# Four Mamba layers over prefixed sequences, then cross-attention and an MLP

A Trainium2 kernel in raw Bass, and a series of changes to it. Each change is traced through the code, then its result is given.

`mamba_layers` walks through 16 units, one per layer and batch entry, and each unit has 16 steps, one per scan state. The tensor engine issues projection chunks, spreads B and C rows into `bc_ps` and adds the finished states up in `y_ps`; the scalar engine copies PSUM out and computes the decays in `dA`. The vector engine does the norms, the convolution and the softplus series, and GPSIMD multiplies states by C, gates and adds the residual. While unit i runs, `PLAN` places the chunks of unit i + 1 and the `op` chunks of unit i - 1 in its steps, and a prologue does the former work for unit 0. Counting semaphores order the engines: a chunk's reader waits for `made`, the next writer of its bank waits for `emptied`.

## The inputs

The reference program's inputs, by name, type and shape:

~~~text
x: float32 [4, 512, 256]
ctx_768: float32 [4, 64, 192]
L0_xattn_pre_w1: float32 [192, 256]
L0_xattn_pre_w2: float32 [256, 256]
L0_xattn_norm_w: float32 [4, 256]
L0_xattn_in_proj_w: float32 [4, 1024, 256]
L0_xattn_conv_w: float32 [4, 512, 4]
L0_xattn_conv_b: float32 [4, 512]
L0_xattn_x_proj_w: float32 [4, 48, 512]
L0_xattn_dt_proj_w: float32 [4, 512, 16]
L0_xattn_dt_proj_b: float32 [4, 512]
L0_xattn_A_log: float32 [4, 512, 16]
L0_xattn_D_param: float32 [4, 512]
L0_xattn_out_proj_w: float32 [4, 256, 512]
L0_xattn_final_norm_w: float32 [256]
L1_xattn_ln1_w: float32 [256]
L1_xattn_ln1_b: float32 [256]
L1_xattn_ln2_w: float32 [192]
L1_xattn_ln2_b: float32 [192]
L1_xattn_ln3_w: float32 [256]
L1_xattn_ln3_b: float32 [256]
L1_xattn_Wq: float32 [256, 256]
L1_xattn_Wkv: float32 [192, 512]
L1_xattn_Wproj: float32 [256, 256]
L1_xattn_bproj: float32 [256]
L1_xattn_W1: float32 [256, 1024]
L1_xattn_b1: float32 [1024]
L1_xattn_W2: float32 [1024, 256]
L1_xattn_b2: float32 [256]
~~~

## The kernel

This version passes the check below. Parts that the changes do not touch are left out, as marked.

~~~python
from contextlib import ExitStack
import concourse.bass as bass
from concourse import mybir
F32 = mybir.dt.float32
BF16 = mybir.dt.bfloat16
U32 = mybir.dt.uint32
ALU = mybir.AluOpType
ACT = mybir.ActivationFunctionType
AX_X = mybir.AxisListType.X
P = 128
B = 4
S = 512
PRE = 64
T = PRE + S
HALF = T // 2
D = 256
KD = D // P
DC = 192
KC = 2
PC = DC // KC
DI = 2 * D
ET = DI // P
NS = 16
R = D // 16
NX = R + 2 * NS
TAPS = 4
L = 4
UNITS = L * B
W = ET * T
BANK = 512
EPS = 1e-5
SMALL = 2.0 ** -6
HEADS = 16
HD = D // HEADS
GH = 8
HID = 4 * D
KH = HID // P
LN_EXP = "natural_log_exp_and_others"
SLOTS = 4
def mamba_xattn_kernel(nc, xT, ctxT, pre_w1, pre_w2, norm_w, in_w, conv_w, conv_b, x_w, dt_w, dt_b,
                       a_log, d_skip, out_w, fin_w, ln1, ln2, ln3, wq, wkv, wproj, bproj, w1, b1, w2, b2,
                       outT):
    with ExitStack() as top:
        def sb(name, shape, dt=F32, ctx=top):
            return ctx.enter_context(nc.sbuf_tensor(name, shape, dt))
        def sem(name):
            return top.enter_context(nc.semaphore(name))
# ... lines 48 to 54 left out
def mamba_layers(nc, top, h, ones, ident, xT, ctxT, pre_w1, pre_w2, norm_w, in_w, conv_w, conv_b,
                 x_w, dt_w, dt_b, a_log, d_skip, out_w):
    with ExitStack() as ctx:
        def sb(name, shape, dt=F32):
            return ctx.enter_context(nc.sbuf_tensor(name, shape, dt))
        def psum(name, shape):
            return ctx.enter_context(nc.psum_tensor(name, shape, F32))
        def sem(name):
            return top.enter_context(nc.semaphore(name))
# ... lines 64 to 67 left out
        NPA = ET * TAPS + ET + ET + KD
# ... lines 69 to 132 left out
        xp_mm = sem("xp_mm")
        xdbl_ok = sem("xdbl_ok")
        part_op = sem("part_op")
        dt_mm = sem("dt_mm")
# ... lines 137 to 145 left out
        dbu_ok = sem("dbu_ok")
        scanned = sem("scanned")
        c_mul = sem("c_mul")
        y_mm = sem("y_mm")
        y_out = sem("y_out")
        y_skip = sem("y_skip")
        gated = sem("gated")
        op_mm = sem("op_mm")
        op_out = sem("op_out")
        res_ok = sem("res_ok")
        SP_ACT, SER, PART = 6, 10, 5
        PLAN = ((0, None, (0,)), (0, "ss", (0, 1)), (2, "xi", (0, 1, 2)), (3, "xi", (3, 4)), (4, "xi", (5,)), (4, "op", (0,)),
                (5, "xi", (6,)), (5, "op", (1,)), (6, "xi", (7,)), (6, "op", (2,)), (7, "z", (0,)), (7, "op", (3,)),
                (8, "z", (1, 2, 3)), (9, "z", (4, 5)), (9, "xp", (0,)), (10, "xp", (1,)), (10, "dt", (0, 1)),
                (11, "dt", (2, 3)), (11, "z", (6,)), (12, "dt", (4, 5)), (13, "z", (7,)), (13, "dt", (6, 7)))
        plan = [[(kind, c) if kind else None for at, kind, cs in PLAN if at == n for c in cs] for n in range(NS)]
        KINDS = {"ss": (ss_mm, ln_ms, 2), "xi": (xi_mm, xraw_ok, 2 * ET), "z": (z_mm, z_copied, 2 * ET),
                 "xp": (xp_mm, xdbl_ok, 2), "dt": (dt_mm, dtx_ok, 2 * ET), "op": (op_mm, op_out, 2 * KD)}
        DA_SLOT = [n % 3 for n in range(NS - 1)] + [1]
        DA_PREV = [max(m for m in range(-NS, n) if DA_SLOT[m % NS] == DA_SLOT[n]) for n in range(NS)]
        DECAYS = [(1,), (2, 3)] + [(n + 2,) for n in range(2, NS - 2)] + [(), (NS,)]
        CONVS = (3, 4, 6, 7)
        LAG = 2
        hs = lambda half: slice(HALF * half, HALF * half + HALF)
        def chunks(i, ahead):
            has_op = not (isinstance(i, int) and i < 1)
            return [[m if m and (has_op if m[0] == "op" else ahead) else None for m in step] for step in plan]
        def of_unit(i, m):
            return i - 1 if m[0] == "op" else i + 1
        def made(i, m):
            return KINDS[m[0]][0], KINDS[m[0]][2] * of_unit(i, m) + m[1] + 1
        def emptied(i, m):
            return KINDS[m[0]][1], KINDS[m[0]][2] * of_unit(i, m) + m[1] + 1
        def over_units(eng, unit):
            unit(0, 0, True)
            with eng.Fori(0, (UNITS - 2) // 2) as j:
                unit(2 * j + 1, 1, True)
                unit(2 * j + 2, 0, True)
            unit(UNITS - 1, (UNITS - 1) % 2, False)
        block = ctx.enter_context(nc.Block())
        @block.sync
        def _(sp):
            sp.dma_start(cT, ctxT.rearrange("(k p) t -> p k t", p=PC)).then_inc(pre_in, 16)
            sp.dma_start(pw1, pre_w1.rearrange("(k p) d -> p k d", p=PC)).then_inc(pre_in, 16)
            sp.dma_start(pw2, pre_w2.rearrange("(k p) d -> p k d", p=P)).then_inc(pre_in, 16)
            o = 0
            for src, n in ((conv_w, ET * TAPS), (conv_b, ET), (dt_b, ET), (norm_w, KD)):
                sp.dma_start(par_all[:, :, o:o + n], src.rearrange("p (l e) -> p l e", l=L)).then_inc(par_in, 16)
                o += n
            sp.dma_start(h[:, 0, :, PRE:T], xT[0:P].rearrange("p (b t) -> p b t", b=B)).then_inc(x_in, 16)
            sp.dma_start(h[:, 1, :, PRE:T], xT[P:D].rearrange("p (b t) -> p b t", b=B)).then_inc(x_in, 16)
            def load_a(l):
                sp.dma_start(w_in[:], in_w[l].rearrange("(k p) e -> p k e", p=P)).then_inc(wA_in, 16)
                sp.dma_start(w_x[:], x_w[l].rearrange("(k p) e -> p k e", p=P)).then_inc(wA_in, 16)
                sp.dma_start(w_dt[2 * NS:NX, :], dt_w[l]).then_inc(wA_in, 16)
            def load_o(l):
                sp.dma_start(w_out[:], out_w[l].rearrange("(k p) e -> p k e", p=P)).then_inc(wO_in, 16)
# ... lines 203 to 213 left out
        def _(pool):
# ... lines 215 to 224 left out
            def gate(m, p):
                pool.wait_ge(y_skip, m + 1)
                pool.wait_ge(sz_ok, m + 1)
                nc.gpsimd.tensor_tensor(xc[p][:], dt[p][:], sz[p][:], ALU.mult).then_inc(gated, 1)
            def residual(m, p):
                pool.wait_ge(op_out, 2 * KD * (m + 1))
                t = h[:, :, m % B, :]
                nc.gpsimd.tensor_tensor(t, t, dt[p][:, 0:KD, :], ALU.add).then_inc(res_ok, 1)
            def scaled_input(k, p, g):
                e = slice(2 * g, 2 * g + 2)
                pool.wait_ge(sp_op, 2 * k + g + 1)
                nc.gpsimd.tensor_tensor(u[p][:, e, :], dt[p][:, e, :], xc[p][:, e, :],
                                        ALU.mult).then_inc(u_ok, 1)
            def unit(i, p, ahead):
                q = 1 - p
                before = not (isinstance(i, int) and i == 0)
                for n in range(NS):
                    s = n % SLOTS
                    if ahead and n in (14, 15):
                        scaled_input(i + 1, q, n - 14)
                    pool.wait_ge(c_ok, NS * i + n + 1)
                    pool.wait_ge(scanned, NS * i + n + 1)
                    nc.gpsimd.tensor_tensor(st[s][:], st[s][:], Cs[s][:].unsqueeze(1).broadcast_to([P, ET, T]),
                                            ALU.mult).then_inc(c_mul, 1)
                    if before and n == 3:
                        gate(i - 1, q)
                    if before and n == 9:
                        residual(i - 1, q)
            scaled_input(0, 0, 0)
            scaled_input(0, 0, 1)
            over_units(pool, unit)
            last = UNITS - 1
            gate(last, last % 2)
            residual(last, last % 2)
        @block.tensor
        def _(pe):
            def chunk(i, q, m, before):
                kind, c = m
                half, et = c % 2, c // 2
                o = pj_ps[:, 0:HALF]
                if before:
                    pe.wait_ge(*emptied(*before))
                if kind == "ss":
                    if c == 0:
                        pe.wait_ge(squares, i + 2)
                    pairs = [(ones[:], sq[:, kd, hs(half)]) for kd in range(KD)]
                elif kind in ("xi", "z"):
                    if m == ("xi", 0):
                        pe.wait_ge(xn_ok, i + 2)
                        pe.wait_ge(wA_in, 48 * ((i + 1) // B + 1))
                    col = (et + (ET if kind == "z" else 0)) * P
                    pairs = [(w_in[:, kd, col:col + P], xn[:, kd, hs(half)]) for kd in range(KD)]
                elif kind == "xp":
                    if c == 0:
                        pe.wait_ge(xc_ok, i + 2)
                    o = pj_ps[0:NX, 0:HALF]
                    pairs = [(w_x[:, e, :], xc[q][:, e, hs(half)]) for e in range(ET)]
                elif kind == "dt":
                    pairs = [(w_dt[2 * NS:NX, et * P:et * P + P], xdbl[2 * NS:NX, hs(half)])]
                elif kind == "op":
                    if c == 0:
                        pe.wait_ge(gated, i)
                        pe.wait_ge(wO_in, 16 * ((i - 1) // B + 1))
                    pairs = [(w_out[:, e, et * P:et * P + P], xc[q][:, e, hs(half)]) for e in range(ET)]
                for n, (lhsT, rhs) in enumerate(pairs):
                    mm = nc.tensor.matmul(o, lhsT, rhs, start=n == 0, stop=n == len(pairs) - 1)
                mm.then_inc(KINDS[kind][0], 1)
            def with_before(i, ahead):
                before = (i - 1, ("dt", 2 * ET - 1)) if not (isinstance(i, int) and i < 0) else None
                out = []
                for step in chunks(i, ahead):
                    out.append([])
                    for m in step:
                        out[-1].append(m and (m, before))
                        before = (i, m) if m else before
                return out
            def spread(i, p, n, which):
                if which == 0:
                    if n == 0:
                        pe.wait_ge(part_op, PART * (i + 1))
                    if not (isinstance(i, int) and i == 0 and n == 0):
                        pe.wait_ge(c_ok, NS * i + n)
                else:
                    pe.wait_ge(b_ok, NS * i + n + 1)
                row = which * NS + n
                for half in range(2):
                    mm = nc.tensor.matmul(bc_ps[:, half, 0:HALF], pick[:, row:row + 1].broadcast_to([96, P]),
                                          bcs[p][:, hs(half)], start=True, stop=True)
                mm.then_inc(bc_mm, 1)
            def state_sum(i, n, cs):
                if n == 0 and 0 in cs:
                    if not (isinstance(i, int) and i == 0):
                        pe.wait_ge(y_out, i)
                if 0 in cs:
                    pe.wait_ge(c_mul, NS * i + n + 1)
                s = st[n % SLOTS][:].rearrange("p e t -> p (e t)")
                for c in cs:
                    lo, hi = c * BANK, min(W, (c + 1) * BANK)
                    mm = nc.tensor.matmul(y_ps[:, lo:hi], ident[:], s[:, lo:hi], start=n == 0, stop=n == NS - 1)
                if 4 in cs:
                    mm.then_inc(y_mm, 1)
            def unit(i, p, ahead):
                q = 1 - p
                steps = with_before(i, ahead)
                for n in range(NS):
                    todo = [(lambda m=m: chunk(i, q, *m)) if m else (lambda: None) for m in steps[n]]
                    todo += [lambda: None] * (3 - len(todo))
                    go = n < NS - 1 or ahead
                    nxt = (i, p, n + 1) if n < NS - 1 else (i + 1, q, 0)
                    old = (i, n - LAG) if n >= LAG else (i - 1, n - LAG + NS)
                    have = n >= LAG or not (isinstance(i, int) and i == 0)
                    todo[0]()
                    if go:
                        spread(*nxt, 1)
                    if have:
                        state_sum(*old, (0, 1, 2))
                    todo[1]()
                    if have:
                        state_sum(*old, (3, 4))
                    if n < NS - 2 or ahead:
                        spread(*((i, p, n + 2) if n < NS - 2 else (i + 1, q, n + 2 - NS)), 0)
                    todo[2]()
            pe.wait_ge(pre_in, 48)
            for m in range(KD):
                for k in range(KC):
                    mm = nc.tensor.matmul(y_ps[:, m * BANK:m * BANK + B * PRE], pw1[:, k, m * P:m * P + P],
                                          cT[:, k, :], start=k == 0, stop=k == KC - 1)
                mm.then_inc(pre_mm, 1)
            pe.wait_ge(pre_act, KD)
            for m in range(KD):
                for k in range(KD):
                    mm = nc.tensor.matmul(y_ps[:, (2 + m) * BANK:(2 + m) * BANK + B * PRE],
                                          pw2[:, k, m * P:m * P + P], p1[:, k, :],
                                          start=k == 0, stop=k == KD - 1)
                mm.then_inc(pre_mm, 1)
            pe.wait_ge(zeroed, 5)
            pe.wait_ge(consts, 6)
            for step in with_before(-1, True):
                for m in step:
                    if m:
                        chunk(-1, 0, *m)
            spread(0, 0, 0, 0)
            spread(0, 0, 0, 1)
            spread(0, 0, 1, 0)
            over_units(pe, unit)
            for n in range(NS - LAG, NS):
                state_sum(UNITS - 1, n, range(5))
            for c in range(2 * KD):
                chunk(UNITS, (UNITS - 1) % 2, ("op", c),
                      (UNITS, ("op", c - 1)) if c else (UNITS - 1, ("op", 2 * KD - 1)))
        @block.scalar
        def _(act):
            def take_chunk(i, q, m):
                kind, c = m
                half, et = c % 2, c // 2
                k = i + 1
                src = pj_ps[:, 0:HALF]
                func, bias = ACT.Copy, 0.0
                act.wait_ge(*made(i, m))
                if kind == "ss":
                    if c == 0 and not (isinstance(k, int) and k == 0):
                        act.wait_ge(xn_ok, k)
                    dst, func, bias = rstd[:, hs(half)], ACT.Ln, eps[:, 0:1]
                elif kind == "xi":
                    dst = xraw[et][:, hs(half)]
                elif kind == "z":
                    if c == 0 and not (isinstance(k, int) and k < 2):
                        act.wait_ge(gated, k - 1)
                    dst = sz[q][:, et, hs(half)]
                elif kind == "xp":
                    if c == 0 and not (isinstance(k, int) and k == 0):
                        act.wait_ge(part_op, PART * k)
                        act.wait_ge(dt_mm, 2 * ET * k)
                    src, dst = pj_ps[0:NX, 0:HALF], xdbl[:, hs(half)]
                elif kind == "dt":
                    if c == 0:
                        act.wait_ge(xc_ok, k + 1)
                    dst, func, bias = u[q][:, et, hs(half)], ACT.Identity, dtb(et)
                elif kind == "op":
                    dst = dt[q][:, et, hs(half)]
                nc.scalar.activation(dst, src, func, bias=bias).then_inc(KINDS[kind][1], 1)
            def take_y(m, p):
                act.wait_ge(y_mm, NS * (m + 1))
                act.wait_ge(dA_ok, NS * (m + 1))
                nc.scalar.activation(dt[p][:].rearrange("p e t -> p (e t)"), y_ps[:, 0:W],
                                     ACT.Copy).then_inc(y_out, 1)
            def square(k, bsel):
                if not (isinstance(k, int) and k < 2):
                    act.wait_ge(scanned, NS * (k - 2) + 6)
                if not (isinstance(k, int) and k == 0):
                    act.wait_ge(sp_op, 2 * k)
                nc.scalar.activation(sq, h[:, :, bsel, :], ACT.Square).then_inc(squares, 1)
            def finish_rstd(k):
                act.wait_ge(ln_ms, 2 * k + 2)
                nc.scalar.activation(rstd[:], rstd[:], ACT.Exp, scale=-0.5).then_inc(rstd_ok, 1)
            def silu_z(k, p):
                act.wait_ge(z_copied, 2 * ET * k + 2 * ET)
                nc.scalar.activation(sz[p][:], sz[p][:], ACT.Silu).then_inc(sz_ok, 1)
                nc.scalar.preload_act_table_set(LN_EXP)
            def silu_xc(k, p):
                act.wait_ge(conv_op, TAPS * ET * (k + 1))
                if not (isinstance(k, int) and k < 2):
                    act.wait_ge(op_mm, 2 * KD * (k - 1))
                nc.scalar.activation(xc[p][:], u[p][:], ACT.Silu).then_inc(xc_ok, 1)
                nc.scalar.preload_act_table_set(LN_EXP)
            def softplus(k, p, g):
                e = slice(2 * g, 2 * g + 2)
                act.wait_ge(dtx_ok, 2 * ET * k + ET * (g + 1))
                if g == 1:
                    act.wait_ge(z_mm, 2 * ET * (k + 1))
                else:
                    if not (isinstance(k, int) and k < 2):
                        act.wait_ge(res_ok, k - 1)
                nc.scalar.activation(wexp[:, e, :], u[p][:, e, :], ACT.Abs).then_inc(sp_act, 1)
                act.wait_ge(sp_act, SP_ACT * k + 3 * g + 1)
                nc.scalar.activation(wexp[:, e, :], wexp[:, e, :], ACT.Exp, scale=-1.0).then_inc(sp_act, 1)
                act.wait_ge(sp_act, SP_ACT * k + 3 * g + 2)
                nc.scalar.activation(dt[p][:, e, :], wexp[:, e, :], ACT.Ln, bias=1.0).then_inc(sp_act, 1)
            def decay(i, p, n, ets):
                if 0 in ets:
                    if n == 0:
                        act.wait_ge(sp_op, 2 * (i + 1))
                        if not (isinstance(i, int) and i == 0):
                            act.wait_ge(dA_ok, NS * i)
                        layer = i // B
                        nc.scalar.activation(nega[:], nega_all[:, layer, :], ACT.Copy).then_inc(nega_cur, 1)
                        act.wait_ge(nega_cur, i + 1)
                    if not (isinstance(i, int) and i == 0 and DA_PREV[n] < 0):
                        act.wait_ge(scanned, NS * i + DA_PREV[n] + 1)
                for et in ets:
                    a = nc.scalar.activation(dA[DA_SLOT[n]][:, et, 1:T], dt[p][:, et, 1:T], ACT.Exp,
                                             scale=nega[:, et * NS + n:et * NS + n + 1])
                if ET - 1 in ets:
                    a.then_inc(dA_ok, 1)
            def take_row(i, n, which):
                act.wait_ge(bc_mm, 2 * (NS * i + n) + which + 1)
                if which == 0:
                    if not (isinstance(i, int) and i == 0 and n < 2):
                        act.wait_ge(dbu_ok, NS * i + n - 1)
                    dst, ok = Bs[n % 2], b_ok
                else:
                    if not (isinstance(i, int) and i == 0 and n < SLOTS):
                        act.wait_ge(c_mul, NS * i + n - SLOTS + 1)
                    dst, ok = Cs[n % SLOTS], c_ok
                nc.scalar.activation(dst[:].rearrange("p (a c) -> p a c", a=2), bc_ps[:, :, 0:HALF],
                                     ACT.Copy).then_inc(ok, 1)
            def after_step(k, p, n):
                if n == 0:
                    finish_rstd(k)
                elif n == 8:
                    silu_xc(k, p)
                elif n == 11:
                    softplus(k, p, 0)
                elif n == 13:
                    softplus(k, p, 1)
                elif n == 14:
                    silu_z(k, p)
            def unit(i, p, ahead):
                q = 1 - p
                steps = chunks(i, ahead)
                for n in range(NS):
                    nxt = (i, p, n + 1) if n < NS - 1 else (i + 1, q, 0)
                    go = n < NS - 1 or ahead
                    if n == 0 and ahead:
                        square(i + 1, (i + 1) % B)
                    todo = [(lambda m=m: take_chunk(i, q, m)) if m else (lambda: None) for m in steps[n]]
                    todo += [lambda: None] * (3 - len(todo))
                    if n == LAG and not (isinstance(i, int) and i == 0):
                        take_y(i - 1, q)
                    ahd = [(i, p, m) if m < NS else (i + 1, q, 0) for m in DECAYS[n] if m < NS or ahead]
                    for m in ahd[:1]:
                        decay(*m, (0,))
                    todo[0]()
                    if go:
                        take_row(nxt[0], nxt[2], 1)
                    for m in ahd[:1]:
                        decay(*m, (1, 2))
                    todo[1]()
                    for m in ahd[:1]:
                        decay(*m, (3,))
                    if n < NS - 2 or ahead:
                        take_row(*((i, n + 2) if n < NS - 2 else (i + 1, n + 2 - NS)), 0)
                    todo[2]()
                    for m in ahd[1:]:
                        decay(*m, range(ET))
                    if ahead:
                        after_step(i + 1, q, n)
            for m in range(KD):
                act.wait_ge(pre_mm, m + 1)
                nc.scalar.activation(p1[:, m, :], y_ps[:, m * BANK:m * BANK + B * PRE],
                                     ACT.Silu).then_inc(pre_act, 1)
            nc.scalar.preload_act_table_set(LN_EXP)
            act.wait_ge(par_in, 96)
            nc.scalar.activation(nega_all[:], nega_all[:], ACT.Exp).then_inc(a_exp, 1)
            act.wait_ge(h_pre, KD)
            act.wait_ge(x_in, 32)
            act.wait_ge(zeroed, 5)
            square(0, 0)
            for n, step in enumerate(chunks(-1, True)):
                for m in step:
                    if m:
                        take_chunk(-1, 0, m)
                after_step(0, 0, n)
            act.wait_ge(a_neg, 1)
            take_row(0, 0, 0)
            decay(0, 0, 0, (0, 1, 2, 3))
            take_row(0, 0, 1)
            take_row(0, 1, 0)
            over_units(act, unit)
            take_y(UNITS - 1, (UNITS - 1) % 2)
            for c in range(2 * KD):
                take_chunk(UNITS, (UNITS - 1) % 2, ("op", c))
        @block.vector
        def _(dve):
            def copy_params(k):
                if not (isinstance(k, int) and k == 0):
                    dve.wait_ge(dtx_ok, 2 * ET * k)
                nc.vector.tensor_copy(par[:], par_all[:, k // B, :]).then_inc(par_cur, 1)
                dve.wait_ge(par_cur, k + 1)
            def norm(k):
                dve.wait_ge(rstd_ok, k + 1)
                for kd in range(KD):
                    a = nc.vector.scalar_tensor_tensor(out=xn[:, kd, :], in0=h[:, kd, k % B, :], scalar=nw(kd),
                                                       in1=rstd[:], op0=ALU.mult, op1=ALU.mult)
                a.then_inc(xn_ok, 1)
            def skip(m, p):
                dve.wait_ge(y_out, m + 1)
                for et in range(ET):
                    a = nc.vector.scalar_tensor_tensor(out=dt[p][:, et, :], in0=xc[p][:, et, :],
                                                       scalar=dskip[:, m // B, et:et + 1],
                                                       in1=dt[p][:, et, :], op0=ALU.mult, op1=ALU.add)
                a.then_inc(y_skip, 1)
            def conv(k, p, et):
                if et == 0 and not (isinstance(k, int) and k < 2):
                    dve.wait_ge(dbu_ok, NS * (k - 1))
                dve.wait_ge(xraw_ok, 2 * (ET * k + et) + 2)
# ... lines 561 to 569 left out
            def split(k, p):
                n = 2 * NS
                dve.wait_ge(xdbl_ok, 2 * k + 2)
                if not (isinstance(k, int) and k < 2):
                    dve.wait_ge(c_ok, NS * (k - 1))
                part = [bcs[p][n * j:n * j + n, :] for j in range(3)]
                src = xdbl[0:n, :]
                for j in range(3):
                    nc.vector.tensor_copy(part[j], src).then_inc(part_op, 1)
                    dve.wait_ge(part_op, PART * k + 2 * j + 1)
                    if j < 2:
                        nc.vector.tensor_tensor(rest, src, part[j], ALU.subtract).then_inc(part_op, 1)
                        dve.wait_ge(part_op, PART * k + 2 * j + 2)
                        src = rest
            def softplus(k, p, g, ops):
                e = slice(2 * g, 2 * g + 2)
                w, s, l, x = wexp[:, e, :], ser[:, e, :], dt[p][:, e, :], u[p][:, e, :]
                if 0 in ops:
                    dve.wait_ge(sp_act, SP_ACT * k + 3 * g + 3)
                    nc.vector.tensor_scalar(s, w, 1.0 / 3.0, -0.5, ALU.mult, ALU.add).then_inc(ser_op, 1)
                if 1 in ops:
                    dve.wait_ge(ser_op, SER * k + 5 * g + 1)
                    nc.vector.tensor_tensor(s, s, w, ALU.mult).then_inc(ser_op, 1)
                if 2 in ops:
                    dve.wait_ge(ser_op, SER * k + 5 * g + 2)
                    nc.vector.scalar_tensor_tensor(out=s, in0=s, scalar=1.0, in1=w, op0=ALU.add,
                                                   op1=ALU.mult).then_inc(ser_op, 1)
                if 3 in ops:
                    dve.wait_ge(ser_op, SER * k + 5 * g + 3)
                    nc.vector.tensor_scalar(w, w, SMALL, None, ALU.is_lt).then_inc(ser_op, 1)
                if 4 in ops:
                    dve.wait_ge(ser_op, SER * k + 5 * g + 4)
                    nc.vector.memset(carrier[:], 0.0)
                    nc.vector.copy_predicated(l, w.bitcast(U32), s).then_inc(ser_op, 1)
                if 5 in ops:
                    dve.wait_ge(ser_op, SER * k + 5 * g + 5)
                    nc.vector.scalar_tensor_tensor(out=l, in0=x, scalar=0.0, in1=l, op0=ALU.max,
                                                   op1=ALU.add).then_inc(sp_op, 1)
            def unit(i, p, ahead):
                q = 1 - p
                first = isinstance(i, int) and i == 0
# ... lines 611 to 650 left out
            dve.wait_ge(a_exp, 1)
            nc.vector.tensor_scalar(nega_all[:], nega_all[:], -1.0, None, ALU.mult).then_inc(a_neg, 1)
            dve.wait_ge(par_in, 96)
            dve.wait_ge(x_in, 32)
# ... lines 655 to 663 left out
def attention_block(nc, top, h, ones, ident, ctxT, fin_w, ln1, ln2, ln3, wq, wkv, wproj, bproj,
                    w1, b1, w2, b2, outT):
    with ExitStack() as ctx:
        def sb(name, shape, dt=F32):
            return ctx.enter_context(nc.sbuf_tensor(name, shape, dt))
        def psum(name, shape):
            return ctx.enter_context(nc.psum_tensor(name, shape, F32))
        def sem(name):
            return top.enter_context(nc.semaphore(name))
        CT = B * PRE
        QT = S // P
        G = D // P
        PAIRS = HEADS // 2
        PG = GH // 2
        SCALE = HD ** -0.5
# ... lines 679 to 750 left out
        USES = ([("ms", "act"), ("mean1", "dve"), ("var1", "act")] + [(f"q{m}", "act") for m in range(G)]
                + [(f"o{g}", "act") for g in range(G)] + [(f"p{m}", "dve") for m in range(KD)]
                + [("mean3", "dve"), ("var3", "act"), ("pad", None)])
        MLP = KH + KD
        NAMES = [u for u, _ in USES]
        N_USES = len(USES) - 1
        N_ACT = sum(e == "act" for _, e in USES)
        N_DVE = sum(e == "dve" for _, e in USES)
        assert len(USES) % 2 == 0
        def v_ps(b):
            t = (sc[:].rearrange("p h k -> p (h k)"), tp[:].rearrange("p j t -> p (j t)"))[b // 2]
            return t[:, b % 2 * BANK:b % 2 * BANK + D]
        def bank(use):
            return pj[NAMES.index(use) % 2]
        def taken(b, use):
            at = NAMES.index(use)
            who = USES[at][1]
            n = sum(e == who for _, e in USES[:at + 1])
            return (by_act, N_ACT * b + n) if who == "act" else (by_dve, N_DVE * b + n)
        def before(use):
            at = NAMES.index(use) - 2
            ago = 0 if at >= 0 else 1
            at %= len(USES)
            if USES[at][1] is None:
                at -= 2
            return NAMES[at], ago
        def filled(b, use):
            return N_USES * b + NAMES.index(use) + 1
        block = ctx.enter_context(nc.Block())
        @block.sync
        def _(sp):
# ... lines 782 to 784 left out
            for t, src in ((fin_s, fin_w), (ln1_s, ln1), (ln3_s, ln3), (bp_s, bproj), (b1_s, b1), (b2_s, b2)):
                sp.dma_start(t[:], src).then_inc(w_in, 16)
            for t, src, ok in ((wq_s, wq, w_in), (wp_s, wproj, w_in), (w1_s, w1, mlp_w_in), (w2_s, w2, mlp_w_in)):
                sp.dma_start(t[:], src.rearrange("(k p) e -> p k e", p=P)).then_inc(ok, 16)
            with sp.Fori(0, B) as b:
                for kd in range(KD):
# ... lines 791 to 826 left out
        def _(pe):
            def begin(b, use):
                prev, ago = before(use)
                if not (ago and isinstance(b, int) and b == 0):
                    pe.wait_ge(*taken(b - ago, prev))
            def project(b, use, pairs, cols=S):
                begin(b, use)
                for n, (lhsT, rhs) in enumerate(pairs):
                    mm = nc.tensor.matmul(bank(use)[:, 0:cols], lhsT, rhs, start=n == 0, stop=n == len(pairs) - 1)
                mm.then_inc(pj_mm, 1)
# ... lines 837 to 860 left out
            def mean_of(t):
                return [(ones[:], t[:, k, :]) for k in range(KD)]
            def scores(b, t):
                if not (isinstance(b, int) and b == 0 and t == 0):
                    pe.wait_ge(shifted, QT * b + t)
                for g in range(G):
                    mm = nc.tensor.matmul(sc[:, g * GH:(g + 1) * GH, :].rearrange("p h k -> p (h k)"),
                                          qT[:, g, t * P:t * P + P], kblk[:, g].rearrange("p h k -> p (h k)"),
                                          start=True, stop=True)
                mm.then_inc(sc_mm, 1)
            def turn(b, t):
                pe.wait_ge(att_ok, QT * b + t + 1)
                pe.wait_ge(aT_ok, QT * b + t)
                e = ex[t % 2][:].rearrange("p (j two) k -> p j (two k)", two=2)
                for j in range(PAIRS):
                    mm = nc.tensor.transpose(tp[:, j, :], e[:, j, :], ident[:])
                mm.then_inc(tp_mm, 1)
            def hidden(m, *js):
                for j in js:
                    if j == 0:
                        pe.wait_ge(xn_ok, 2 * (m + 1))
                    elif j >= 2:
                        pe.wait_ge(mlp_out, MLP * m + j - 1)
                    for k in range(KD):
                        mm = nc.tensor.matmul(mj[j % 2][:], w1_s[:, k, j * P:j * P + P], xn3[:, k, :],
                                              start=k == 0, stop=k == KD - 1)
                    mm.then_inc(mlp_mm, 1)
            def result(m, j):
                pe.wait_ge(mlp_out, MLP * m + KH + j - 1)
                for k in range(KH):
                    if j == 0 and k in (0, KH // 2):
                        pe.wait_ge(gelu_ok, 2 * m + (1 if k == 0 else 2))
                    mm = nc.tensor.matmul(mj[j % 2][:], w2_s[:, k, j * P:j * P + P], hT[:, k, :],
                                          start=k == 0, stop=k == KH - 1)
                mm.then_inc(mlp_mm, 1)
# ... lines 896 to 942 left out
        def _(act):
            def rstd(b, use, nth):
                act.wait_ge(pj_mm, filled(b, use))
                act.wait_ge(xh_ok, 3 * b + nth)
                nc.scalar.activation(rs[:], bank(use)[:], ACT.Ln, bias=eps[:, 0:1]).then_inc(by_act, 1)
                act.wait_ge(*taken(b, use))
                nc.scalar.activation(rs[:], rs[:], ACT.Exp, scale=-0.5).then_inc(rs_ok, 1)
            def shift(b, nth, ln, dst):
                act.wait_ge(xh_ok, 3 * b + nth)
                for k in range(KD):
                    a = nc.scalar.activation(dst[:, k, :], xm[:, k, :], ACT.Identity,
                                             bias=ln[:, KD + k:KD + k + 1])
                a.then_inc(xn_ok, 1)
# ... lines 956 to 958 left out
            act.wait_ge(c_mm, 2)
            nc.scalar.activation(crs[:], pj[1][0:PC, 0:CT], ACT.Ln, bias=eps[0:PC, 0:1]).then_inc(c_act, 1)
            act.wait_ge(c_act, 2)
            nc.scalar.activation(crs[:], crs[:], ACT.Exp, scale=-0.5).then_inc(c_act, 1)
# ... lines 963 to 966 left out
            for g in range(G):
                act.wait_ge(c_mm, 3 + g)
                nc.scalar.activation(kT[:, g, :], pj[g][:, 0:CT], ACT.Copy).then_inc(kv_out, 1)
            for b in range(B):
                for odd in range(2):
                    act.wait_ge(c_mm, 2 + G + 2 * b + odd + 1)
                    rows = slice(odd * PRE, odd * PRE + PRE)
                    nc.scalar.activation(vdup[rows, b, :], v_ps(b)[rows], ACT.Copy).then_inc(kv_out, 1)
            act.wait_ge(w_in, 128)
            def gelu(m):
                half = KH // 2
                for n in range(2):
                    act.wait_ge(mlp_out, MLP * m + half * (n + 1))
                    e = hT[:, half * n:half * n + half, :]
                    nc.scalar.activation(e, e, ACT.Gelu).then_inc(gelu_ok, 1)
                nc.scalar.preload_act_table_set(LN_EXP)
# ... lines 983 to 1009 left out
            def unload(b, t):
                act.wait_ge(tp_mm, QT * b + t + 1)
                nc.scalar.activation(aT[:, :, t * P:t * P + P], tp[:], ACT.Copy).then_inc(aT_ok, 1)
# ... lines 1013 to 1017 left out
        def _(dve):
# ... lines 1019 to 1030 left out
            dve.wait_ge(w_in, 128)
            def scale(b, nth, src, dst, w):
                dve.wait_ge(rs_ok, 3 * b + nth + 1)
                for k in range(KD):
                    a = nc.vector.scalar_tensor_tensor(out=dst(k), in0=src(k), scalar=w[:, k:k + 1], in1=rs[:],
                                                       op0=ALU.mult, op1=ALU.mult)
                return a
            def centre(b, use, src):
                dve.wait_ge(pj_mm, filled(b, use))
                m = bank(use)[:].unsqueeze(1).broadcast_to([P, KD, S])
                nc.vector.tensor_tensor(xm[:], src[:], m, ALU.subtract).then_inc(by_dve, 1)
            def hidden_out(m, *js):
                for j in js:
                    dve.wait_ge(mlp_mm, MLP * m + j + 1)
                    nc.vector.tensor_scalar(hT[:, j, :], mj[j % 2][:], b1_s[:, j:j + 1], None,
                                            ALU.add).then_inc(mlp_out, 1)
            def result_out(m, j):
                dve.wait_ge(mlp_mm, MLP * m + KH + j + 1)
                dve.wait_ge(stored, 16 * KD * (m + 1))
                nc.vector.scalar_tensor_tensor(out=res[:, j, :], in0=mj[j % 2][:], scalar=b2_s[:, j:j + 1],
                                               in1=xr[:, j, :], op0=ALU.add, op1=ALU.add).then_inc(mlp_out, 1)
            def softmax_shift(b, t):
                p = t % 2
                dve.wait_ge(sc_mm, QT * b + t + 1)
                nc.vector.tensor_reduce(mx[p][:], sc[:], AX_X, ALU.max).then_inc(mx_ok, 1)
                dve.wait_ge(mx_ok, QT * b + t + 1)
                if t >= 2:
                    dve.wait_ge(tp_mm, QT * b + t - 1)
                nc.vector.tensor_tensor(ex[p][:], sc[:], mx[p][:].unsqueeze(2).broadcast_to([P, HEADS, PRE]),
                                        ALU.subtract).then_inc(shifted, 1)
# ... lines 1061 to 1091 left out
            def normalise(b, t):
                p = t % 2
                dve.wait_ge(ex_ok, QT * b + t + 1)
                nc.vector.tensor_reduce(den[p][:], ex[p][:], AX_X, ALU.add).then_inc(den_ok, 1)
                dve.wait_ge(den_ok, QT * b + t + 1)
                nc.vector.reciprocal(den[p][:], den[p][:]).then_inc(rden_ok, 1)
                dve.wait_ge(rden_ok, QT * b + t + 1)
                nc.vector.tensor_tensor(ex[p][:], ex[p][:], den[p][:].unsqueeze(2).broadcast_to([P, HEADS, PRE]),
                                        ALU.mult).then_inc(att_ok, 1)
# ... lines 1101 to 1106 left out
def kernel(**a):
# ... lines 1108 to 1113 left out
    def columns(v, p=P):
        return np.moveaxis(v.reshape(*v.shape[:-1], -1, p), -1, 0).reshape(p, -1)
    def per_channel(v):
        return v.reshape(L, ET, P, -1).transpose(2, 0, 1, 3).reshape(P, -1)
# ... lines 1118 to 1138 left out
    args = {n: nc.dram_tensor(n + "_dram", v.shape, mybir.dt.from_np(v.dtype), kind="ExternalInput").ap()
            for n, v in arrays.items()}
    outT = nc.dram_tensor("outT_dram", (KD, B, P, S), F32, kind="ExternalOutput").ap()
# ... lines 1142 to 1146 left out
~~~

## The check

Each version is built for the chip and then run in the instruction-level simulator with its race detector on. The run must end, and the outputs must be finite and agree with the reference within bounds. A version can fail by a data race (a PSUM bank conflict among them), a semaphore race, a deadlock, NaN or inf, wrong values, a read of memory that it has not written, or a refusal by the build. The simulator fills memory that was never written with NaN and refuses most reads of bytes that still belong to an earlier tile.

## Change 1, to the kernel above

~~~diff
--- before.py
+++ after.py
@@ -158,6 +158,9 @@
                 (5, "xi", (6,)), (5, "op", (1,)), (6, "xi", (7,)), (6, "op", (2,)), (7, "z", (0,)), (7, "op", (3,)),
                 (8, "z", (1, 2, 3)), (9, "z", (4, 5)), (9, "xp", (0,)), (10, "xp", (1,)), (10, "dt", (0, 1)),
                 (11, "dt", (2, 3)), (11, "z", (6,)), (12, "dt", (4, 5)), (13, "z", (7,)), (13, "dt", (6, 7)))
+        FIRST = [(kind, c) for kind, n in (("ss", 2), ("xi", 2 * ET), ("z", 2 * ET), ("xp", 2), ("dt", 2 * ET))
+                 for c in range(n)]
+        AHEAD_BANKS = 4
         plan = [[(kind, c) if kind else None for at, kind, cs in PLAN if at == n for c in cs] for n in range(NS)]
         KINDS = {"ss": (ss_mm, ln_ms, 2), "xi": (xi_mm, xraw_ok, 2 * ET), "z": (z_mm, z_copied, 2 * ET),
                  "xp": (xp_mm, xdbl_ok, 2), "dt": (dt_mm, dtx_ok, 2 * ET), "op": (op_mm, op_out, 2 * KD)}
@@ -170,6 +173,12 @@
         def chunks(i, ahead):
             has_op = not (isinstance(i, int) and i < 1)
             return [[m if m and (has_op if m[0] == "op" else ahead) else None for m in step] for step in plan]
+        def pj(i, m):
+            rows = NX if m[0] == "xp" else P
+            if isinstance(i, int) and i < 0:
+                lo = FIRST.index(m) % AHEAD_BANKS * BANK
+                return y_ps[0:rows, lo:lo + HALF]
+            return pj_ps[0:rows, 0:HALF]
         def of_unit(i, m):
             return i - 1 if m[0] == "op" else i + 1
         def made(i, m):
@@ -261,7 +270,7 @@
             def chunk(i, q, m, before):
                 kind, c = m
                 half, et = c % 2, c // 2
-                o = pj_ps[:, 0:HALF]
+                o = pj(i, m)
                 if before:
                     pe.wait_ge(*emptied(*before))
                 if kind == "ss":
@@ -277,9 +286,10 @@
                 elif kind == "xp":
                     if c == 0:
                         pe.wait_ge(xc_ok, i + 2)
-                    o = pj_ps[0:NX, 0:HALF]
                     pairs = [(w_x[:, e, :], xc[q][:, e, hs(half)]) for e in range(ET)]
                 elif kind == "dt":
+                    if c == 0:
+                        pe.wait_ge(xdbl_ok, 2 * (i + 2))
                     pairs = [(w_dt[2 * NS:NX, et * P:et * P + P], xdbl[2 * NS:NX, hs(half)])]
                 elif kind == "op":
                     if c == 0:
@@ -359,10 +369,8 @@
                 mm.then_inc(pre_mm, 1)
             pe.wait_ge(zeroed, 5)
             pe.wait_ge(consts, 6)
-            for step in with_before(-1, True):
-                for m in step:
-                    if m:
-                        chunk(-1, 0, *m)
+            for n, m in enumerate(FIRST):
+                chunk(-1, 0, m, (-1, FIRST[n - AHEAD_BANKS]) if n >= AHEAD_BANKS else None)
             spread(0, 0, 0, 0)
             spread(0, 0, 0, 1)
             spread(0, 0, 1, 0)
@@ -378,7 +386,7 @@
                 kind, c = m
                 half, et = c % 2, c // 2
                 k = i + 1
-                src = pj_ps[:, 0:HALF]
+                src = pj(i, m)
                 func, bias = ACT.Copy, 0.0
                 act.wait_ge(*made(i, m))
                 if kind == "ss":
@@ -395,7 +403,7 @@
                     if c == 0 and not (isinstance(k, int) and k == 0):
                         act.wait_ge(part_op, PART * k)
                         act.wait_ge(dt_mm, 2 * ET * k)
-                    src, dst = pj_ps[0:NX, 0:HALF], xdbl[:, hs(half)]
+                    dst = xdbl[:, hs(half)]
                 elif kind == "dt":
                     if c == 0:
                         act.wait_ge(xc_ok, k + 1)
@@ -520,16 +528,21 @@
             act.wait_ge(x_in, 32)
             act.wait_ge(zeroed, 5)
             square(0, 0)
-            for n, step in enumerate(chunks(-1, True)):
-                for m in step:
-                    if m:
-                        take_chunk(-1, 0, m)
-                after_step(0, 0, n)
+            for m in FIRST:
+                if m == ("xi", 0):
+                    finish_rstd(0)
+                elif m == ("xp", 0):
+                    silu_xc(0, 0)
+                elif m == ("dt", 4):
+                    softplus(0, 0, 0)
+                take_chunk(-1, 0, m)
+            softplus(0, 0, 1)
             act.wait_ge(a_neg, 1)
             take_row(0, 0, 0)
             decay(0, 0, 0, (0, 1, 2, 3))
             take_row(0, 0, 1)
             take_row(0, 1, 0)
+            silu_z(0, 0)
             over_units(act, unit)
             take_y(UNITS - 1, (UNITS - 1) % 2)
             for c in range(2 * KD):
~~~

The first unit's projection chunks run in `FIRST` order through four `y_ps` banks, with a new `xdbl_ok` wait before the first `dt` chunk and `silu_z(0, 0)` issued later. Two things are to be checked: whether every access to a `y_ps` bank finishes before its next matmul owner writes there, `state_sum` included, and whether the reordered scalar, tensor and vector prologues never wait on each other in a cycle.

`FIRST` holds 28 chunks, and `pj` gives chunk n the `y_ps` bank n % 4. Ahead of them the tensor engine waits for `pre_act` at `KD`, and `ss` 0 waits for `squares`, raised behind `act.wait_ge(h_pre, KD)`, so the preamble's results have left. From n = 4 each chunk waits for `emptied` of `FIRST[n - AHEAD_BANKS]`, the bank's previous owner. The last owners are `dt` 4 to 7; unit 0's `ss` 0 in step 0 waits for `dtx_ok` at 8, and `state_sum` starts in step 2.

`silu_xc(0, 0)` waits for `conv_op` at 16; `conv` needs `xraw_ok` up to 8, raised by copies issued earlier. `xp` 0 waits for `xc_ok` at 1, behind all `z` matmuls. `dt` 0 waits for `xdbl_ok` at 2, behind both `xp` groups. `rstd_ok`, `xraw_ok`, `xdbl_ok` and `sp_act` reach the unchanged vector queue in their former sequence. `sz_ok`, now later, serves unit 0's gate, issued in unit 1. No circle closes.

Verdict: it passes the check.

Result: the version passed the check.

## Change 2, on top of change 1

This one passes the check and is taken as given; later changes start from it.

~~~diff
--- before.py
+++ after.py
@@ -300,7 +300,7 @@
                     mm = nc.tensor.matmul(o, lhsT, rhs, start=n == 0, stop=n == len(pairs) - 1)
                 mm.then_inc(KINDS[kind][0], 1)
             def with_before(i, ahead):
-                before = (i - 1, ("dt", 2 * ET - 1)) if not (isinstance(i, int) and i < 0) else None
+                before = (i - 1, ("dt", 2 * ET - 1))
                 out = []
                 for step in chunks(i, ahead):
                     out.append([])
~~~

## Change 3, on top of change 2

~~~diff
--- before.py
+++ after.py
@@ -347,13 +347,15 @@
                     if go:
                         spread(*nxt, 1)
                     if have:
-                        state_sum(*old, (0, 1, 2))
+                        state_sum(*old, (0, 1))
                     todo[1]()
-                    if have:
-                        state_sum(*old, (3, 4))
                     if n < NS - 2 or ahead:
                         spread(*((i, p, n + 2) if n < NS - 2 else (i + 1, q, n + 2 - NS)), 0)
+                    if have:
+                        state_sum(*old, (2, 3))
                     todo[2]()
+                    if have:
+                        state_sum(*old, (4,))
             pe.wait_ge(pre_in, 48)
             for m in range(KD):
                 for k in range(KC):
~~~

On the tensor engine, `state_sum` is split into three parts, the `which == 0` `spread` moves ahead of the last two, and part `(4,)` follows `todo[2]()`. Two things are to be checked: whether the chunk in `todo[2]` waits on nothing that needs the `y_mm` increment now behind it, and whether the `c_mul` and `y_out` waits made in part `(0, 1)` cover the later parts.

Step n adds state n - 2, so its `y_mm` releases an `st` slot that state n + 2 takes next, because `SLOTS` is 4. The chunk in `todo[2]` waits for `emptied` of `todo[1]`; `xp` 0 in step 9 also waits for `xc_ok`, raised after step 8. The moved `spread` waits for `c_ok` of row n + 1. Ahead of the `todo[1]` copy the scalar engine takes that row, which needs `c_mul` of state n - 3, and `decay` waits for `scanned` of state n or earlier. State n reuses the slot of state n - 4, summed two steps before. In step 14 the moved `spread` also waits for `part_op` of unit i + 1; the split that raises it feeds that unit's row 0, so the vector engine does it before that unit's state 0, and state 15 reuses the slot of state 11, summed in step 13. `take_y` in step 2 needs `y_mm` at 16 * i; that sum stands in step 1, which has no chunk. No circle forms.

Part `(0, 1)` holds 0, so both waits precede every part. `c_mul` counts one multiply over the whole slot, `y_out` one activation over `y_ps[:, 0:W]`, all five banks. The Trainium skill's page "TensorE: Matmul & The Clock Gate" has matmuls complete in program order, so `y_mm` still follows the slot's last read.

Verdict: it passes the check.

Result: the version passed the check.

## Change 4, on top of change 2

~~~diff
--- before.py
+++ after.py
@@ -506,13 +506,15 @@
                     if go:
                         take_row(nxt[0], nxt[2], 1)
                     for m in ahd[:1]:
-                        decay(*m, (1, 2))
+                        decay(*m, (1,))
                     todo[1]()
+                    if n < NS - 2 or ahead:
+                        take_row(*((i, n + 2) if n < NS - 2 else (i + 1, n + 2 - NS)), 0)
+                    for m in ahd[:1]:
+                        decay(*m, (2,))
+                    todo[2]()
                     for m in ahd[:1]:
                         decay(*m, (3,))
-                    if n < NS - 2 or ahead:
-                        take_row(*((i, n + 2) if n < NS - 2 else (i + 1, n + 2 - NS)), 0)
-                    todo[2]()
                     for m in ahd[1:]:
                         decay(*m, range(ET))
                     if ahead:
~~~

On the scalar engine, `decay` is split further, the `which == 0` `take_row` moves ahead of `ets` `(2,)`, and `todo[2]()` ahead of `(3,)`. Two things are to be checked: whether `take_row` and `todo[2]` wait on nothing that needs the `dA_ok` increment now behind them, and whether scalar reads of `bc_ps` and `pj_ps` still follow the order in which the tensor engine fills them.

In steps 2 to 13 `DECAYS` names state n + 2, so the late `dA_ok` is that state's. `take_row` for row n + 2 waits for `dbu_ok` of state n and for `bc_mm`. The `spread` raising that count waits for `c_ok` of row n + 1, taken earlier in the step, and follows the sum of state n - 2. The decays of states up to n were issued in earlier steps. `todo[2]` waits for its matmul, which waits for `emptied` of `todo[1]`; `xp` 0 adds counts of the preceding unit and, for its matmul, `xc_ok`, raised after step 8. Steps 0, 1 and 15 also name states later than the one waited for. None of these waits needs the late increment.

The tensor engine issues `todo[0]`, a C row, `todo[1]`, a B row, `todo[2]`, with sums between. The scalar engine reads `todo[0]`, C row, `todo[1]`, B row, `todo[2]`, so the orders agree. `dA_ok` sits on `et` 3; the Trainium skill's page "PSUM — Partial Sum Buffer" calls the ScalarE queue strict FIFO, so it covers the earlier three.

Verdict: it passes the check.

Result: the version passed the check.

## Change 5, on top of change 2

~~~diff
--- before.py
+++ after.py
@@ -347,13 +347,15 @@
                     if go:
                         spread(*nxt, 1)
                     if have:
-                        state_sum(*old, (0, 1, 2))
+                        state_sum(*old, (0, 1))
                     todo[1]()
-                    if have:
-                        state_sum(*old, (3, 4))
                     if n < NS - 2 or ahead:
                         spread(*((i, p, n + 2) if n < NS - 2 else (i + 1, q, n + 2 - NS)), 0)
+                    if have:
+                        state_sum(*old, (2, 3))
                     todo[2]()
+                    if have:
+                        state_sum(*old, (4,))
             pe.wait_ge(pre_in, 48)
             for m in range(KD):
                 for k in range(KC):
@@ -403,7 +405,7 @@
                     if c == 0 and not (isinstance(k, int) and k == 0):
                         act.wait_ge(part_op, PART * k)
                         act.wait_ge(dt_mm, 2 * ET * k)
-                    dst = xdbl[:, hs(half)]
+                    src, dst = pj_ps[0:NX, 0:HALF], xdbl[:, hs(half)]
                 elif kind == "dt":
                     if c == 0:
                         act.wait_ge(xc_ok, k + 1)
@@ -506,13 +508,15 @@
                     if go:
                         take_row(nxt[0], nxt[2], 1)
                     for m in ahd[:1]:
-                        decay(*m, (1, 2))
+                        decay(*m, (1,))
                     todo[1]()
+                    if n < NS - 2 or ahead:
+                        take_row(*((i, n + 2) if n < NS - 2 else (i + 1, n + 2 - NS)), 0)
+                    for m in ahd[:1]:
+                        decay(*m, (2,))
+                    todo[2]()
                     for m in ahd[:1]:
                         decay(*m, (3,))
-                    if n < NS - 2 or ahead:
-                        take_row(*((i, n + 2) if n < NS - 2 else (i + 1, n + 2 - NS)), 0)
-                    todo[2]()
                     for m in ahd[1:]:
                         decay(*m, range(ET))
                     if ahead:
~~~

The change interleaves `state_sum` and `decay` more finely with chunks and row copies, and `take_chunk` names `pj_ps[0:NX, 0:HALF]` as the `xp` source. Two things are to be checked: whether that source is where `chunk` puts `xp` for every unit, the prologue's `i = -1` included, and whether no wait ahead of the later `y_mm` and `dA_ok` increments depends on them.

`FIRST.index(m)` for `xp` 0 is 18, so with i = -1 `pj` returns rows 0 to 47 of `y_ps` bank 18 % 4 = 2, and `xp` 1 gets bank 3. `chunk` writes there through `o = pj(i, m)` and raises `xp_mm`. `take_chunk(-1, 0, m)` passes its wait on that count, but the `xp` branch has replaced `src` by `pj_ps[0:NX, 0:HALF]`. The first matmul into `pj_ps` is `ss` 0 of unit 0, issued behind all 28 chunks, and `dt` 0 among them waits for both `xp` copies. The copy therefore reads 48 x 288 words of `pj_ps` that no matmul has filled. For i >= 0 `pj` returns that same slice, so later units are served.

In step n the late `y_mm` frees the `st` slot of state n + 2, and the late `dA_ok` is for a state later than n, while `dbu_ok` and `scanned` are waited for at state n or earlier. That place holds. The prologue's read is refused; on a chip `xdbl` would take leftover PSUM contents.

Verdict: it reads memory that it has not written, or goes out of bounds.

Result: the version read memory that it had not written, or went out of bounds.

~~~text
RuntimeError: Attempt to read data for psum tensor pj_ps (id: 3) accessed memory that's uninitialized
~~~

## Change 6, on top of change 2

~~~diff
--- before.py
+++ after.py
@@ -288,8 +288,6 @@
                         pe.wait_ge(xc_ok, i + 2)
                     pairs = [(w_x[:, e, :], xc[q][:, e, hs(half)]) for e in range(ET)]
                 elif kind == "dt":
-                    if c == 0:
-                        pe.wait_ge(xdbl_ok, 2 * (i + 2))
                     pairs = [(w_dt[2 * NS:NX, et * P:et * P + P], xdbl[2 * NS:NX, hs(half)])]
                 elif kind == "op":
                     if c == 0:
~~~

The change removes the tensor engine's explicit `xdbl_ok` wait before the first `dt` chunk of each unit. Two things are to be checked: whether in the prologue the waits left to `chunk` order both `xp` copies into `xdbl` before the `dt` matmuls read it, and whether in later units the `emptied` wait on the preceding chunk gives that same order.

In `FIRST` the `xp` chunks have indices 18 and 19 and `dt` 0 has index 20. Its remaining wait is `emptied` of `FIRST[16]`, `z` 6, that is `z_copied` at 7. `xp` 0 already waited for `xc_ok`, which `silu_xc(0, 0)` raises after the copy of `z` 7, so that count is met when `dt` 0 comes up. Once `xp` 0's group has raised `xp_mm` to 1, the scalar engine copies it into `xdbl[:, hs(half)]`, columns 0 to 287 of 48 rows. Meanwhile the tensor engine issues four matmuls for `xp` 1 and then `dt` 0, which reads rows 32 to 47 of those columns. The copy waits for `xp_mm` only and `dt` 0 for `z_copied` only, so write and read of `xdbl` are unordered. `dt` 1 has the same fault on the other half; `dt` 2 and 3 wait for `xdbl_ok` at 1 and 2.

In later units `with_before` puts `xp` 1 ahead of `dt` 0, and `emptied` gives `xdbl_ok` at 2 * (i + 1) + 2, the removed number. Those units stay ordered; the prologue races.

Verdict: it fails with a data race.

Result: the version failed with a data race.

~~~text
RaceCondition: Single-core race (core 0)
WRITE(rstd) without proper synchronization with prior op READ(rstd) which is PE instruction #53, but this WRITE is only synchronized with PE instructions through #48.
Prior Instruction I-543 :  PE Matmult wait:S[z_copied]>=7 out=[dt.float32@y_ps_set:[[2560, 128], [1, 288]]] in=[dt.float32@rstd_set+18432:[[576, 16], [1, 288]], dt.float32@w_dt_set+16384:[[512, 16], [1, 128]]] start_tensor_calc=True stop_tensor_calc=True tile_size=(32, 128) tile_position=(32, 0)  update:S[dt_mm]++1
Current Instruction I-1922 : ACT Activation wait:S[xp_mm]>=1 out=[dt.float32@rstd_set:[[576, 48], [1, 288]]] in=[dt.float32@y_ps_set+1024:[[2560, 48], [1, 288]], 0, 1, 0] func=ActivationFunctionType.Copy  update:S[xdbl_ok]++1
~~~
